# A change to a kernel

A Trainium2 kernel in raw Bass. Each change is traced through the code before it is run; then its result is given, and at the end why.

## The inputs

From the reference program:

~~~python
kernel_name = 'mk_macaron_d1_jaxref_r8_7b21a2'
_drawn_inputs = setup_inputs
def setup_inputs(seed: int=0):
    np.random.seed(seed)
    _w = jnp.asarray
    def _L0_attn_setup():
        import jax, jax.numpy as jnp
        import numpy as np
        HIDDEN = 256
        N_HEADS = 16
        N_KV_HEADS = 4
        HEAD_DIM = 128
        THETA = 10000.0
        MASK_NEG = -2.3819763e+38
        def apply_rotary_emb(x, theta=THETA):
            B, S, H, D = x.shape
            half = D // 2
            freqs = 1.0 / theta ** (jnp.arange(0, D, 2, dtype=jnp.float32) / D)
            ang = jnp.arange(S, dtype=jnp.float32)[:, None] * freqs[None, :]
            cos = jnp.cos(ang)[None, :, None, :]
            sin = jnp.sin(ang)[None, :, None, :]
            xf = x.astype(jnp.float32)
            x1, x2 = (xf[..., :half], xf[..., half:])
            real = x1 * cos - x2 * sin
            imag = x1 * sin + x2 * cos
            return jnp.concatenate([real, imag], axis=-1).astype(x.dtype)
        key = jax.random.key(seed)
        k1, k2, k3 = jax.random.split(key, 3)
        B, S = (2, 256)
        lim_qkv = 1.0 / np.sqrt(HIDDEN)
        lim_o = 1.0 / np.sqrt(N_HEADS * HEAD_DIM)
        x = jax.random.normal(k1, (B, S, HIDDEN), dtype=jnp.float32)
        Wqkv = jax.random.uniform(k2, (HIDDEN, (N_HEADS + 2 * N_KV_HEADS) * HEAD_DIM), minval=-lim_qkv, maxval=lim_qkv, dtype=jnp.float32)
        Wo = jax.random.uniform(k3, (N_HEADS * HEAD_DIM, HIDDEN), minval=-lim_o, maxval=lim_o, dtype=jnp.float32)
        return {'x': x, 'Wqkv': Wqkv, 'Wo': Wo}
    _L0_attn_in = _L0_attn_setup()
    def _L0_ffn_setup():
        import jax, jax.numpy as jnp
        import numpy as np
        B, T, D, F, E, K = (2, 128, 256, 96, 16, 2)
        key = jax.random.key(seed)
        k0, k1, k2, k3, k4 = jax.random.split(key, 5)
        scale = 0.02
        return {'x': jax.random.normal(k0, (B, T, D), dtype=jnp.float32), 'router_w': jax.random.normal(k1, (D, E), dtype=jnp.float32) * scale, 'gate_w': jax.random.normal(k2, (E, D, F), dtype=jnp.float32) * scale, 'up_w': jax.random.normal(k3, (E, D, F), dtype=jnp.float32) * scale, 'down_w': jax.random.normal(k4, (E, F, D), dtype=jnp.float32) * scale}
    _L0_ffn_in = _L0_ffn_setup()
    _d = {'L0_attn_x': _L0_attn_in['x'], 'L0_attn_Wqkv': _L0_attn_in['Wqkv'], 'L0_attn_Wo': _L0_attn_in['Wo'], 'L0_ffn_router_w': _L0_ffn_in['router_w'], 'L0_ffn_gate_w': _L0_ffn_in['gate_w'], 'L0_ffn_up_w': _L0_ffn_in['up_w'], 'L0_ffn_down_w': _L0_ffn_in['down_w']}
    _x0 = _d['L0_attn_x']
    _d['L0_attn_x'] = jax.random.normal(jax.random.fold_in(jax.random.key(seed), 1), (4, 512, 256), dtype=_x0.dtype)
    del _x0
    return _d
def setup_inputs(seed=0):
    import zlib
    import numpy as np
    out = dict(_drawn_inputs(seed))
    spreads = {}
    factors = {'L0_ffn_router_w': 8.0,
     'L0_ffn_gate_w': 7.789,
     'L0_ffn_up_w': 7.719,
     'L0_ffn_down_w': 7.69}
    for name, (base, spread) in spreads.items():
        noise = np.random.default_rng([zlib.crc32(name.encode()), seed]).standard_normal(out[name].shape)
        drawn = base * np.exp(spread * noise) if base else spread * noise
        out[name] = jnp.asarray(drawn.astype(out[name].dtype))
    for name, factor in factors.items():
        out[name] = (out[name] * factor).astype(out[name].dtype)
    return out
~~~

## The kernel

This version passes the check below. Parts that the changes do not touch are left out, as marked.

~~~python
from contextlib import ExitStack
import concourse.bass as bass
import numpy as np
from concourse import mybir
F32 = mybir.dt.float32
F32R = mybir.dt.float32r
BF16 = mybir.dt.bfloat16
I32 = mybir.dt.int32
U32 = mybir.dt.uint32
ALU = mybir.AluOpType
ACT = mybir.ActivationFunctionType
AX_X = mybir.AxisListType.X
P = 128
EPS = 1e-5
TOP = 3.4028234e38
class Pool:
    def __init__(self, z, p, n, b0, b1, tiles, halves):
        self.p, self.n, self.b0, self.b1, self.tiles, self.halves = p, n, b0, b1, tiles, halves
        self.nt = (b1 - b0) * z.T
        self.t0 = b0 * z.T
        self.nh = self.nt // 2
        self.pairs = 2 * self.nt * P
        self.tokens = n * z.N + self.t0
        self.nr = 2 * self.nt
        self.ns = self.nr + z.E - 1
        self.end = tiles + self.ns
class Sizes:
    def __init__(self, x, wqkv, wo, router, gate):
        self.B, self.S, self.D = x
        self.E, _, self.F = gate
        self.T = self.S // P
        self.K = self.D // P
# ... lines 33 to 35 left out
        self.N = self.B * self.T
# ... lines 37 to 40 left out
def build(nc, A, z):
    with ExitStack() as ctx:
        program(nc, A, z, ctx)
def program(nc, A, z, ctx):
    B, S, D, E, F, T, K, G, KV, N = z.B, z.S, z.D, z.E, z.F, z.T, z.K, z.G, z.KV, z.N
    pools = []
    for n, b0, b1 in ((0, 0, 1), (0, 1, B), (1, 0, B - 1), (1, B - 1, B)):
        before = pools[-1] if pools else None
        pools.append(Pool(z, len(pools), n, b0, b1, before.end if before else 0,
                          before.halves + before.nh if before else 0))
    MT = max(q.nt for q in pools)
    NFIRST = pools[1].end
    def sb(name, shape, dt, at=ctx):
        return at.enter_context(nc.sbuf_tensor("sb_" + name, shape, dt))
    def sem(name):
        return ctx.enter_context(nc.semaphore(name))
    with ExitStack() as own:
        wF_raw = sb("wF_raw", [P, 40, 512], F32, own)
        wA_raw = sb("wA_raw", [P, 40, 512], F32, own)
    with ExitStack() as own:
        wF_mask = sb("wF_mask", [P, 40, 1024], BF16, own)
    def routing(at, name):
        nt = MT if name == "C" else N
        return {
            "L": sb("L" + name, [P, MT * E], F32, at),
# ... lines 66 to 69 left out
            "lm": sb("lm" + name, [P, 5 if name == "C" else 7, MT], F32, at),
        }
    def placing(at, name):
        return {
            "lg": sb("lg" + name, [P, 3, MT * E], F32, at),
            "mb": sb("mb" + name, [P, 2, MT * E], BF16, at),
            "cb": sb("cb" + name, [P, 2 * P + MT * E + T * E], BF16, at),
            "ex": sb("ex" + name, [P, 7, E], F32, at),
            "exi": sb("exi" + name, [P, 2, E], I32, at),
            "pf": sb("pf" + name, [P, 2, MT], F32, at),
# ... lines 80 to 91 stand in the diff
    x = sb("x", [P, B, T, D], F32)
    xf = sb("xf", [P, K, S], F32)
    work = sb("work", [P, T * D], F32)
    ident = sb("ident", [P, P], F32)
    wgt = sb("wgt", [P, N], F32)
    pos = sb("pos", [P, 2, N], I32)
    tab = sb("tab", [P, 4], I32)
    exponent = sb("exponent", [P, N], F32)
# ... lines 100 to 104 left out
    with ExitStack() as own:
        xT = sb("xT", [P, 2, K * P], F32, own)
        sg = sb("sg", [P, 2, F], F32, own)
        hT = sb("hT", [P, 2, P], F32, own)
        O = routing(own, "O")
        O.update(placing(own, "O"))
# ... lines 111 to 113 left out
    ropeB = sb("ropeB", [P, 2, S], F32)
    cos = sb("cos", [P, S], F32)
    sin = sb("sin", [P, S], F32)
    nmax = sb("nmax", [P, 2, G], F32)
# ... lines 118 to 127 stand in the diff
    x_in = [sem(f"x_in{b}") for b in range(B)]
    w_hi = sem("w_hi")
    w_lo = sem("w_lo")
    ident_in = sem("ident_in")
# ... lines 132 to 135 left out
    out_done = sem("out_done")
# ... lines 137 to 155 left out
    first_in = [sem(f"first_in{r}") for r in range(FR)]
    second_set = sem("second_set")
    scattered = [sem(f"scattered{p}") for p in range(4)]
    xg_in = [sem(f"xg_in{r}") for r in range(XR)]
# ... lines 160 to 162 left out
    silu_done = sem("silu_done")
    h_done = sem("h_done")
    ht_ps = sem("ht_ps")
    ht_done = sem("ht_done")
# ... lines 167 to 172 stand in the diff
    a0T_done = sem("a0T_done")
    ax_hi = sem("ax_hi")
    ax_lo = sem("ax_lo")
    axn_done = sem("axn_done")
# ... lines 177 to 209 left out
    KCOL, VCOL, VALUES = G, G + 1, G + 2
# ... lines 211 to 253 left out
    def group_order(engine, g, table=None, first=False):
        out, due = [], carried.get((engine, g - 1), [])
        for item in (table or ORDER)[engine].split():
# ... lines 257 to 259 left out
            due = [(wait - 1, w) for wait, w in due]
            if what == "recip":
                out += [("ln", k, step) for step in (LN_FIRST if first else LN_AT).get(k, ())]
            if g == LN_GROUP and what in ("J", "Ja", "Jd") and n == VALUES:
                due = [(after, (what, k, -1 - kk)) for kk, after in enumerate(AX_AFTER[what])]
            out += [w for wait, w in due if wait == 0]
            due = [(wait, w) for wait, w in due if wait > 0]
        carried[engine, g] = due
        return out
    AX_AFTER = {"J": (3, 7), "Ja": (2, 5), "Jd": (2, 6)}
# ... lines 270 to 272 left out
    order = [(k, n) for g in range(KV) for w, k, n in group_order("pe", g) if w == "J"]
# ... lines 274 to 284 left out
    def counts_of(b, k, col, counts):
        return counts or [JB[i] * b + v for i, v in enumerate(task_count(k, col))]
    def values_use(g):
        if g == 0:
            return G + 2
        n = next(n for n, (k, c) in enumerate(order) if c == VALUES and k // T == g - 1)
# ... lines 291 to 326 left out
    def qkv_w(g, col, k, part):
        at = (col % 2) * D + k * P
        return wA[:, 2 * (3 * g + col // 2) + part, at:at + P]
    def wo_w(g, h, part):
        hq = G * g + h
        at = (hq % 2) * D
        return wA[:, 2 * (z.UQ + hq // 2) + part, at:at + D]
    SCALE = -float(P) ** -0.5
    def mask_slots(n):
        at = (EVEN, ODD)[n] + 3
# ... lines 337 to 345 left out
    wF_flat = wF_raw[:].rearrange("p a c -> p (a c)")
    wA_flat = wA_raw[:].rearrange("p a c -> p (a c)")
    GU_AT, DN_AT = (0, 12 * 512), (12 * 512, EVEN * 512)
    def gu_w(n, at, width):
        return (wF_flat, wA_flat)[n][:, bass.ds(at + GU_AT[n], width)]
    def dn_w(n, at, width):
        return wF_flat[0:F, bass.ds(at + DN_AT[n], width)]
# ... lines 353 to 366 stand in the diff
        return xf[:].rearrange("p k s -> p (k s)")[:, t * D:(t + 1) * D]
    ROUTE = [O, O, C, O]
    def logit_row(q, t):
        if q.p == 2:
            return ROUTE[q.p]["L"][:, t * E:(t + 1) * E]
        return ps[:, logit_bank(q, t // 2), t * E:(t + 1) * E]
    def top_value(q, t):
        return ROUTE[q.p]["lg"][:, 0, 8 * t:8 * t + 8]
    def top_index(q, t):
        return ROUTE[q.p]["lg"][:, 0, 8 * MT + 8 * t:8 * MT + 8 * t + 8].bitcast(U32)
    def value_of(q, k):
        return ROUTE[q.p]["lg"][:, 0, 0:8 * q.nt].rearrange("p (t c) -> p t c", c=8)[:, :, k]
    def index_of(q, k):
        return ROUTE[q.p]["lg"][:, 0, 8 * MT:8 * MT + 8 * q.nt].bitcast(U32).rearrange("p (t c) -> p t c", c=8)[:, :, k]
    def plane(q, i):
        return ROUTE[q.p]["lg"][:, i - 1, 0:q.nt * E].rearrange("p (e t) -> p e t", e=E)
    def per_token(q, name, i):
        return ROUTE[q.p][name][:, i, 0:q.nt]
    def row_weights(q):
        return rows_of(q)[:, :, D:D + 1].rearrange("p j o -> p (j o)")
    def gap(q, i):
        return per_token(q, "lm", (5 if q.p == 0 else 3) + i)
    def onehot(q, i):
        return ROUTE[q.p]["mb"][:, i, 0:q.nt * E]
    def router_w(q, k):
        return ROUTE[q.p]["cf"][:, k * E:(k + 1) * E]
    def rising(q):
        return ROUTE[q.p]["cf"][:, K * E:(K + 1) * E]
    def slot_index(q):
        return ROUTE[q.p]["cf"][:, (K + 1) * E:(K + 1) * E + 1]
    def upper(q):
        return ROUTE[q.p]["cb"][:, 0:P]
    def ones(q):
        return ROUTE[q.p]["cb"][:, P:2 * P]
    def resets(q):
        at = 2 * P if q.nt == MT else 2 * P + MT * E
        return ROUTE[q.p]["cb"][:, at:at + q.nt * E]
# ... lines 404 to 406 left out
    ONE_YBANK = pools[1].tiles + 21
# ... lines 408 to 420 left out
        at = t * E if q.p == 2 else (2 * h + t) * E
        return ps[:, logit_bank(q, h), at:at + P].rearrange("p (o e) -> p o e", e=E)
    def ranks_at(q):
        return ps[:, rank_bank(q), MT * E:MT * E + q.nt * E]
    def counts_at(q):
        return ps[:, rank_bank(q), 2 * MT * E:2 * MT * E + E]
# ... lines 427 to 434 left out
    def y_bank(s):
        return YBANKS[s % 2] if s >= pools[2].tiles or s < ONE_YBANK else YBANKS[0]
    def y_at(s):
        return ps[:, y_bank(s), 0:D]
    def unit(u):
        return wA[:, 2 * u], wA[:, 2 * u + 1], wA_raw[:, 2 * u + 1]
    GU_PARTS, DN_PARTS = 4, 2
# ... lines 442 to 449 left out
    def spread(items, extra, start=0.0, end=1.0):
        items = list(items)
        L = len(items)
        at = [int(L * (start + (end - start) * j / max(len(extra), 1))) for j in range(len(extra))]
        for j, (a, e) in enumerate(zip(at, extra)):
# ... lines 455 to 459 left out
    def turn_of(engine, b):
        out = []
        for g in range(1, KV + 1):
            items = group_order(engine, g, first=b == 0)
# ... lines 464 to 472 left out
            if (b, g) in GATHERS and engine == "pool":
                items = spread(items, [("gather", 0, j) for j in GATHERS[b, g]], 0.0, 0.5 if g == 1 else 1.0)
            if (b, g) == (0, 1) and engine in ("act", "dve"):
                items = spread(items, [("weights", 0, u) for u in range(LATE, z.UA)], *SPLIT_LATE[engine])
            if b == B - 2 and g == KV:
                items = third_pool(engine, g - KV, items)
                if engine == "pool":
# ... lines 480 to 486 stand in the diff
        "act": {0: [(0, 0.4, range(0, 8))], 1: [(0.13, 0.28, range(12, 16))]},
        "dve": {0: [(0.73, 0.74, range(0, 2)), (0.87, 0.89, range(2, 4)), (0.92, 0.98, range(4, 6))], 1: [(0.48, 0.86, range(12, 19))], 2: [(0.17, 0.4, range(20, 22))]},
        "pool": {2: [(0.29, 1, range(0, 8))], 3: [(0, 1, range(8, 2 * 12))]},
    }
# ... lines 491 to 510 left out
    def third_pool(engine, g, items):
        due = [(int(len(items) * (start + (end - start) * j / len(steps))), n)
               for start, end, steps in SHARES[engine].get(g, []) for j, n in enumerate(steps)]
        out, after = [], AFTER[engine].get(g, {})
        for at, (what, k, n) in enumerate(items):
            out += [("third", 0, step) for place, step in due if place == at]
            out.append((what, k, n))
            step = after.get(f"{what},{k - (g or KV) * T},{n}")
            if step is not None:
                out.append(("third", 0, step))
        return out + [("third", 0, step) for place, step in due if place >= len(items)]
# ... lines 522 to 528 left out
    def steps(n):
        first, second = pools[2 * n:2 * n + 2]
        for i in range(-2, first.ns + second.ns + 2):
            q, at = (first, i) if i < first.ns else (second, i - first.ns)
            yield q, at, first.tiles + i
    def has_tile(n, at):
        return pools[2 * n].tiles <= at < pools[2 * n + 1].end
    def pool_of(at):
        return next(q for q in pools if at < q.end)
# ... lines 538 to 543 stand in the diff
        return 16 * (s // RING + 1)
    def last_in(r, end):
        return max(s for s in range(end) if s % RING == r)
    LOAD_FROM, SPLIT_FROM, LATE = 1, 9, z.UA - 2
# ... lines 548 to 553 left out
    def pair(n, j):
        if n == 1:
            return divmod(j, 2)
        b, r = divmod(j, 2 * T)
        k, t = divmod(r, T)
        return b * T + t, k
    def gathers_of(q):
# ... lines 561 to 567 stand in the diff
    NORMS += [C["rs"][:, :, 0:T], O["rs"][:, :, 0:T]]
    NORMS = list(enumerate(NORMS))
    chain = {"n": 0, "norms": 0}
    block = ctx.enter_context(nc.Block())
    def gate_up_weights(engine, n):
        width = E * z.GU // GU_PARTS
        for i in range(GU_PARTS):
            engine.dma_start((wF_flat, wA_flat)[n][:, GU_AT[n] + i * width:GU_AT[n] + (i + 1) * width],
                             A["wgu"][:, i * width:(i + 1) * width]).then_inc(w_in[n], 16)
    def down_weights(engine, n):
        width = E * D // DN_PARTS
        for i in range(DN_PARTS):
            engine.dma_start(wF_flat[0:F, DN_AT[n] + i * width:DN_AT[n] + (i + 1) * width],
                             A["wdn"][:, i * width:(i + 1) * width]).then_inc(w_in[n], 16)
    @block.sync
    def _(sp):
        def router_constants(q):
            sp.dma_start(ROUTE[q.p]["cf"][:], A["cf"]).then_inc(cf_in, 16)
        def rank_constants(q):
            sp.dma_start(ROUTE[q.p]["cb"][:], A["cb"]).then_inc(cb_in, 16)
        def load_tile(q, s):
            at = q.tiles + s
            if s == 0:
                sp.wait_ge(tab_done, q.p + 1)
            e = nc.values_load(tab[s:s + 1, q.p:q.p + 1], engines=[mybir.EngineType.SP], min_val=max(s - q.nr + 1, 0),
                               max_val=min(s, E - 1),
                               skip_runtime_bounds_check_because="an expert's first visit comes after its number of visits")
            if s == 0:
                sp.wait_ge(scattered[q.p], 16 * q.nt * (1 if q.n == 0 else 2))
            if at >= XR:
                sp.wait_ge(y_evac, at - XR + 1)
            sp.dma_start(tile_at(q, at), xs[q.p][bass.ds(e * -P + s * P, P), :]).then_inc(xg_in[at % XR], 16)
        def store_tile(q, s):
# ... lines 601 to 606 stand in the diff
            loads = [(first, s) for s in range(first.ns)] + [(second, s) for s in range(second.ns)]
            out = 0
# ... lines 609 to 620 stand in the diff
            sp.dma_start(x[:, b], A["x"][b]).then_inc(x_in[b], 16)
            if b == 0:
                sp.dma_start(ident[:], A["ident"]).then_inc(ident_in, 16)
                router_constants(pools[0])
                rank_constants(pools[0])
        gate_up_weights(sp, 0)
        down_weights(sp, 0)
        tiles(pools[0], pools[1], lambda: mask(0), pools[0].ns + 1)
        mask(1)
        for r in range(RING):
            sp.wait_ge(y_out[r], stored(last_in(r, NFIRST)))
        for u in range(LATE, z.UA):
            sp.dma_start(unit(u)[2], A["wattn"][u]).then_inc(raw_in[u], 16)
        sp.wait_ge(proj_done, projected(0))
        router_constants(pools[2])
        sp.wait_ge(proj_done, projected(1))
        rank_constants(pools[2])
        sp.wait_ge(proj_done, projected(KV - 1))
        gate_up_weights(sp, 1)
        sp.wait_ge(pv_done, (B - 1) * PB + tiles_before(LAST_GROUP))
        down_weights(sp, 1)
        sp.wait_ge(wo_done, (G // 2) * ((B - 1) * UB + 2 * T))
        def last_constants():
            sp.wait_ge(pt_done, B * PB)
# ... lines 645 to 653 stand in the diff
        sp.wait_ge(out_done, 16 * (B - 1 + T))
    @block.scalar
    def _(act):
        def load_unit(u):
            act.dma_start(unit(u)[2], A["wattn"][u]).then_inc(raw_in[u], 16)
# ... lines 659 to 662 left out
        def normalise(q, j):
            mv_q, rs_q = ROUTE[q.p]["mv"][:, 4], ROUTE[q.p]["rs"][:, 1]
            t = q.t0 + j
# ... lines 666 to 684 left out
        def gap_tanh(q):
            act.wait_ge(gap_done, q.p + 1)
            nc.scalar.activation(gap(q, 1), gap(q, 0), ACT.Tanh, scale=-0.5).then_inc(gtanh_done, 1)
# ... lines 688 to 693 left out
        def h_copy(s):
            act.wait_ge(ht_ps, s + 1)
            if s >= 2:
                act.wait_ge(y_ps, s - 1)
# ... lines 698 to 709 left out
        def experts(n):
            for q, i, at in steps(n):
# ... lines 712 to 721 left out
                elif at == 0:
                    act.dma_start(cos[:], A["cos"]).then_inc(tab_in, 16)
                elif at == 2:
                    act.dma_start(sin[:], A["sin"]).then_inc(tab_in, 16)
# ... lines 726 to 760 left out
        def rope_hi(b, k, col, counts=None):
# ... lines 762 to 767 left out
            first, dst, part = (first_k(g), k_at(g, 0), slice(0, S)) if col == KCOL else \
# ... lines 769 to 771 left out
        def exp(b, k, h):
# ... lines 773 to 775 left out
            own = prob[k % 2][:, h, 0:(i + 1) * P]
# ... lines 777 to 839 left out
    def _(dve):
        def link(ins):
            ins.then_inc(stat_step, 1)
            chain["n"] += 1
            dve.wait_ge(stat_step, chain["n"])
        def step(ins):
            ins.then_inc(stat_step, 1)
            chain["n"] += 1
# ... lines 848 to 860 left out
        def rsqrt_start(m, q):
            v, y = q[:, 0], q[:, 1]
            settle()
            nc.vector.scalar_tensor_tensor(q[:, 0], m[:, 3], 1.0 / D, m[:, 4], ALU.mult, ALU.add).then_inc(var_done, 1)
# ... lines 865 to 878 left out
        def rsqrt_end(m, q):
            nc.vector.scalar_tensor_tensor(m[:, 4], m[:, 0], -1.0, q[:, 1], ALU.mult, ALU.mult).then_inc(ln_done, 1)
        def rows(q, first, last):
# ... lines 882 to 884 left out
            for j in range(first, last):
                t = q.t0 + j
                at = t if q.p == 1 else j
                nc.vector.tensor_scalar(row(q, j), x[:, t // T, t % T], r["mv"][:, 0, at:at + 1], r["rs"][:, 1, at:at + 1],
                                        ALU.subtract, ALU.mult).then_inc(xn_done[0 if q.p == 1 else q.p], 1)
        def lcopy(q, h):
            dve.wait_ge(logit_done, q.halves + h + 1)
            nc.vector.tensor_copy(ROUTE[q.p]["L"][:, 2 * h * E:2 * (h + 1) * E], logits_at(q, h)).then_inc(lcopy_done, 1)
        def find_top(q, first, last):
# ... lines 894 to 900 left out
            for t in range(first, last):
# ... lines 902 to 905 left out
                else:
                    step(ins)
        def pick(q, k):
            a = rising(q).rearrange("p (e o) -> p e o", o=1).broadcast_to([P, E, q.nt])
            b = index_of(q, k).rearrange("p (o t) -> p o t", o=1).broadcast_to([P, E, q.nt])
            step(nc.vector.tensor_tensor(plane(q, 2 + k), a, b, ALU.is_equal))
            step(nc.vector.tensor_scalar(per_token(q, "lm", k), index_of(q, k), float(P), None, ALU.mult))
        def route(q, part):
# ... lines 914 to 916 left out
            elif part == 3:
                settle()
                nc.vector.tensor_tensor(gap(q, 0), value_of(q, 1), value_of(q, 0), ALU.subtract).then_inc(gap_done, 1)
# ... lines 920 to 924 left out
            else:
# ... lines 926 to 929 left out
                link(nc.vector.tensor_tensor(onehot(q, 0).rearrange("p (e t) -> p e t", e=E), plane(q, 2), plane(q, 3),
                                             ALU.add))
                nc.vector.tensor_tensor_scan(onehot(q, 1), resets(q), onehot(q, 0), 0.0, ALU.mult, ALU.add)\
                  .then_inc(onehot_done, 1)
        def places(q, part):
            r = ROUTE[q.p]
            end, count, first = (r["ex"][:, i] for i in (1, 4, 5))
            place = r["L"][:, 0:q.nt * E]
            if part == 0:
                dve.wait_ge(rank_done, q.p + 1)
                link(nc.vector.tensor_copy(count, counts_at(q)))
                link(nc.vector.tensor_tensor_scan(end, count, count, 0.0, ALU.add, ALU.max))
                link(nc.vector.tensor_tensor(first, end, count, ALU.subtract))
            elif part == 1:
                nc.vector.scalar_tensor_tensor(
                    place.rearrange("p (e t) -> p e t", e=E),
                    first.rearrange("p (e o) -> p e o", o=1).broadcast_to([P, E, q.nt]), 1.0,
                    ranks_at(q).rearrange("p (e t) -> p e t", e=E), ALU.mult, ALU.add).then_inc(rank_read, 1)
                dve.wait_ge(rank_read, q.p + 1)
            elif part == 2:
                at = 0 if q.p == 2 else q.t0
                for k in range(2):
                    link(nc.vector.tensor_tensor(plane(q, 1), plane(q, 2 + k), place.rearrange("p (e t) -> p e t", e=E),
                                                 ALU.mult))
                    link(nc.vector.tensor_reduce(per_token(q, "pf", k), turned(plane(q, 1)), AX_X, ALU.add))
                    nc.vector.tensor_copy(r["to"][:, k, at:at + q.nt], per_token(q, "pf", k)).then_inc(to_done, 1)
                nc.vector.tensor_tensor(pos[:, :, q.t0:q.t0 + q.nt], r["pf"][:, :, 0:q.nt], r["lm"][:, 0:2, 0:q.nt], ALU.add)\
# ... lines 957 to 959 left out
        def visits(q):
            r = ROUTE[q.p]
            scratch, first = r["ex"][:, 3], r["ex"][:, 5]
            link(nc.vector.tensor_scalar(r["exi"][:, 0], first, float(q.pairs - 1), None, ALU.min))
            link(nc.vector.tensor_scalar(r["exi"][:, 1], r["exi"][:, 0], 7, None, ALU.logical_shift_right))
            link(nc.vector.scalar_tensor_tensor(scratch, r["exi"][:, 1], slot_index(q), rising(q), ALU.subtract, ALU.add))
            link(nc.vector.tensor_scalar(scratch, scratch, 0.0, None, ALU.is_le))
            link(nc.vector.tensor_reduce(r["cnt"][:, 0:1], scratch, AX_X, ALU.add))
            nc.vector.tensor_scalar(tab[:, q.p:q.p + 1], r["cnt"][:, 0:1], -1.0, None, ALU.add).then_inc(tab_done, 1)
# ... lines 969 to 978 stand in the diff
            nc.vector.tensor_tensor(rest, raw, hi.bitcast(F32), ALU.subtract).then_inc(w_lo, 1)
        def h(s):
# ... lines 981 to 992 stand in the diff
                dve.wait_ge(acc_in[t], accumulated(1))
                norm_stats(stats, 0, t, t)
            if i == 19:
                mean_start(stats, mv)
# ... lines 997 to 999 left out
            if i in (21, 22):
                for t in range(2 * (i - 21), 2 * (i - 20)):
                    ins = nc.vector.tensor_scalar(a0_row(t), x[:, 0, t], mv[:, 0, t:t + 1], rs[:, 1, t:t + 1],
                                                  ALU.subtract, ALU.mult)
                ins.then_inc(axn_done, 1)
            elif i == 25:
                for kk in range(K):
                    dve.wait_ge(ax_hi, kk + 1)
                    nc.vector.tensor_tensor(xl_at(kk), ps[:, A0BANKS[kk]], xh_at(kk).bitcast(F32), ALU.subtract)\
# ... lines 1009 to 1018 left out
        def last_pool(i):
# ... lines 1020 to 1032 left out
                route(q, 0)
            elif 12 <= i < 18:
                route(q, i - 11)
            elif i == 19:
                shares(q)
# ... lines 1038 to 1045 stand in the diff
                if has_tile(n, at):
                    h(at)
                if q.p == 2 and i == 0:
                    x_add(B - 1, UB - 1, 2)
# ... lines 1050 to 1057 left out
                if q.p == 1:
                    first_norm(i)
                    do(0, BESIDE["dve"].get(i - q.ns, []))
                elif q.p == 2:
                    last_pool(i)
                elif q.p == 3 and ADD_FROM <= i:
                    gather_add(i - ADD_FROM)
        def gather_add(j):
            t, k = pair(1, j)
            xs_t = x[:, t // T, t % T]
# ... lines 1068 to 1076 stand in the diff
            if n < 2:
                if n == 0:
                    dve.wait_ge(proj_done, projected(0))
                    dve.wait_ge(xadd_done, G * UB * (B - 1))
# ... lines 1081 to 1102 left out
        def early_norm(b, n):
# ... lines 1104 to 1114 left out
            else:
                own = slice(b * T, (b + 1) * T)
                nc.vector.scalar_tensor_tensor(early[:, 0, own], mv[:, 0], -1.0, rs[:, 1], ALU.mult, ALU.mult)
                nc.vector.tensor_copy(early[:, 1, own], rs[:, 1]).then_inc(ln_done, 1)
        def task(b, k, col, counts=None):
# ... lines 1120 to 1122 left out
            if col < 0:
                dve.wait_ge(proj_act, c[0] + 1)
                nc.vector.tensor_tensor(xl_at(-1 - col), ps[:, bank], xh_at(-1 - col).bitcast(F32), ALU.subtract)\
                  .then_inc(proj_dve, 1)
                return
            if col == VALUES:
                dve.wait_ge(proj_act, c[0] + 1)
                nc.vector.tensor_tensor(v_at(g, 1), ps[:, bank], v_at(g, 0).bitcast(F32), ALU.subtract).then_inc(proj_dve, 1)
# ... lines 1131 to 1135 left out
            nc.vector.scalar_tensor_tensor(xf[:, rope_slot(col)], ps[:, bank], 1.0 if col == KCOL else SCALE, cos[:],
                                           ALU.mult, ALU.mult).then_inc(proj_dve, 1)
        def rope_lo(r):
            dve.wait_ge(q_hi, r + 1)
            hi, lo = (k_at(0, q) if FIRST[r] == KCOL else q_at(0, FIRST[r], q) for q in (0, 1))
            part = slice(0 if FIRST[r] == KCOL else P, S)
            nc.vector.tensor_tensor(lo[:, part], xf[:, r % 2, part], hi[:, part].bitcast(F32), ALU.subtract)\
# ... lines 1143 to 1158 left out
        def pt_los(b, k, j):
# ... lines 1160 to 1162 left out
            nc.vector.tensor_tensor(pT_at(tb, 1), ps[:, TBANK + tb % 2], pT_at(tb, 0).bitcast(F32), ALU.subtract).then_inc(pt_lo, 1)
# ... lines 1164 to 1168 left out
        def a_los(b, k):
            dve.wait_ge(a_hi, b * UB + k + 1)
            nc.vector.tensor_tensor(a_at(k, 1), ps[:, OBANK], a_at(k, 0).bitcast(F32), ALU.subtract).then_inc(a_lo, 1)
        def x_add(b, k, h):
# ... lines 1173 to 1179 left out
            nc.vector.scalar_tensor_tensor(x[:, b, i], ps[:, wo_bank(b, k, h // 2), at:at + D], rinv[:, k % 4, h:h + 1],
                                           x[:, b, i], ALU.mult, ALU.add).then_inc(xadd_done, 1)
# ... lines 1182 to 1217 left out
        def sort_norm(q):
            m, s = (O[name][:, :, q.t0:q.t0 + q.nt] for name in ("mv", "rs"))
# ... lines 1220 to 1223 left out
            mean_start(O["stats"][:, q.t0:q.t0 + q.nt], m)
# ... lines 1225 to 1228 left out
        def second_norm():
            m, s = (O[name][:, :, T:N] for name in ("mv", "rs"))
# ... lines 1231 to 1237 left out
        for part in (4, 5, 6):
# ... lines 1239 to 1241 left out
        for part in range(3):
# ... lines 1243 to 1247 left out
        for part in (3, 4, 5, 6):
            route(pools[1], part)
        shares(pools[1])
        for part in range(3):
# ... lines 1252 to 1258 left out
        for j in range(pools[3].ns + 2 - ADD_FROM, 2 * N):
            gather_add(j)
    @block.gpsimd
    def _(pool):
# ... lines 1263 to 1265 left out
        def place_of(q, k, t):
            t += 0 if q.p == 2 else q.t0
            return bass.IndirectOffsetOnAxis(ap=ROUTE[q.p]["to"][:, k, t:t + 1], axis=0)
        def scatter(q, n, k):
            if n == 0 and k == 0:
                pool.wait_ge(weight_done, q.p + 1)
# ... lines 1272 to 1279 stand in the diff
            parts = (range(0, q.nt // 2), range(q.nt // 2, q.nt))
            pool.wait_ge(to_done, 2 * q.p + 1)
            pool.wait_ge(weight_done, q.p + 1)
            for part, rows in enumerate(parts):
                for t in rows:
# ... lines 1285 to 1288 left out
                    nc.gpsimd.indirect_dma_start(out=xs[q.p][:], out_offset=place_of(q, 0, t), in_=rows_of(q)[:, t],
                                                 in_offset=None).then_inc(first_in[2 * q.p + part], 16)
            for part, rows in enumerate(parts):
                pool.wait_ge(first_in[2 * q.p + part], 16 * len(rows))
                own = slice(rows.start, rows.stop)
                nc.gpsimd.tensor_copy(row_weights(q)[:, own], wgt[:, q.t0 + rows.start:q.t0 + rows.stop]).then_inc(second_set, 1)
                pool.wait_ge(second_set, 2 * q.p + part + 1)
                pool.wait_ge(to_done, 2 * q.p + 2)
# ... lines 1297 to 1302 stand in the diff
            if j == gathers_of(q)[0]:
                pool.wait_ge(pos_done, q.p + 1)
# ... lines 1305 to 1318 stand in the diff
                                         compute_op=ALU.add).then_inc(acc_in[t], 16)
        def rope(b, k, col, counts=None):
            if col < 0 or col == VCOL:
                return
# ... lines 1323 to 1325 left out
            nc.gpsimd.tensor_tensor(ropeB[:, slot], ropeB[:, slot], sin[:], ALU.mult).then_inc(rope_mul, 1)
            pool.wait_ge(rope_mul, c[1] + 1)
            pool.wait_ge(proj_dve, c[2] + 1)
            nc.gpsimd.tensor_tensor(xf[:, slot], xf[:, slot], ropeB[:, slot], ALU.add).then_inc(rope_sum, 1)
        def rope_lo(b, k, col, counts=None):
# ... lines 1331 to 1334 left out
            part = slice(0 if col == KCOL else P, S)
            nc.gpsimd.tensor_tensor(lo[:, part], xf[:, rope_slot(col), part], hi[:, part].bitcast(F32), ALU.subtract)\
              .then_inc(q_lo, 1)
        def do(b, items):
            for what, k, n in items:
# ... lines 1340 to 1343 left out
                elif what == "gather":
                    gather(0, n)
                elif what == "power":
                    power(*NORMS[n])
                elif what == "third":
                    scatter(pools[2], *divmod(n, 2))
# ... lines 1350 to 1355 left out
        for j in gathers_of(pools[0]):
            gather(0, j)
        power(*NORMS[2])
        pool.wait_ge(tab_in, 32)
        for r in range(G + 1):
            rope(0, -1, FIRST[r], counts=first_counts(r))
        do(0, spread(head_of("pool"), [("gather", 0, j) for j in range(2 * T, 3 * T)], 0.55, 1.0))
        for b in range(B - 1):
# ... lines 1364 to 1375 stand in the diff
            return nc.tensor.matmul(out, lhsT, rhs, start=start, stop=stop)
        third = {"logits": 0, "ranks": 0}
        def logit_transposes(q, h):
            at = q.halves + h
# ... lines 1380 to 1394 left out
        def logits(q, h):
# ... lines 1396 to 1399 left out
            for t in range(2):
                for k in range(K):
                    columns = router_w(q, k).rearrange("p (o e) -> p o e", o=1).broadcast_to([P, P // E, E])
# ... lines 1403 to 1419 left out
        def expert_of(q, s):
            return nc.values_load(tab[s:s + 1, q.p:q.p + 1], engines=[mybir.EngineType.PE], min_val=max(s - q.nr + 1, 0),
                                  max_val=min(s, E - 1),
                                  skip_runtime_bounds_check_because="an expert's first visit comes after its number of visits")
        def tile_transposes(q, s):
            pe.wait_ge(xg_in[s % XR], loaded(s))
            for k in range(K):
                ins = nc.tensor.transpose(x_at(s)[:, k * P:(k + 1) * P], tile_at(q, s)[:, k * P:(k + 1) * P], ident[:])
# ... lines 1428 to 1439 left out
        def down(q, s, e):
# ... lines 1441 to 1447 left out
            if s >= 2:
                pe.wait_ge(y_evac, s - 1 if y_bank(s) != y_bank(s - 1) else s)
            mm(y_at(s), hT[0:F, s % 2], dn_w(q.n, e * D, D), True, True).then_inc(y_ps, 1)
        def beside(q, i):
            if q.p == 1 and i - q.ns in BESIDE["pe"]:
                do(0, BESIDE["pe"][i - q.ns])
            elif q.p == 1 and i == 23:
                pe.wait_ge(axn_done, 2)
                pe.wait_ge(y_evac, ONE_YBANK)
# ... lines 1457 to 1580 left out
        def project(b, k, half):
            g = (k // T) % KV
            pe.wait_ge(a_lo, b * UB + k + 1)
            if b == 0 and k == 0 and half == 0:
                pe.wait_ge(y_evac, NFIRST)
# ... lines 1586 to 1643 left out
def layouts(L0_attn_x, L0_attn_Wqkv, L0_attn_Wo, L0_ffn_router_w, L0_ffn_gate_w, L0_ffn_up_w, L0_ffn_down_w):
# ... lines 1645 to 1649 left out
    B, S, D, T, K, H, KV, G, E, F, N = z.B, z.S, z.D, z.T, z.K, z.H, z.KV, z.G, z.E, z.F, z.N
# ... lines 1651 to 1661 left out
    rising = np.tile(np.arange(E, dtype=f), (P, 1))
# ... lines 1663 to 1688 left out
~~~

## The check

Each version is built for the chip and then run in the instruction-level simulator with its race detector on. The run must end, and the outputs must be finite and agree with the reference within bounds. A version can fail by a data race, a semaphore race, a deadlock, NaN or inf, wrong values, a read of memory that it has not written, or a refusal by the build. The simulator fills memory that was never written with NaN and refuses most reads of bytes that still belong to an earlier tile.

## Change 1, to the kernel above

~~~diff
--- before.py
+++ after.py
@@ -80,12 +80,12 @@
             "cnt": sb("cnt" + name, [P, 2], F32, at),
             "to": sb("to" + name, [P, 2, MT if name == "C" else N], I32, at),
         }
-    RW = D + 1
+    RW = D + 1, D + 2
     with ExitStack() as own:
         sb("wF_below", [P, 40, 512], F32, own)
         lxC = sb("lxC", [P, 1, 512], F32, own)
         C = routing(own, "C")
-        rowC = sb("rowC", [P, MT, RW], F32, own)
+        rowC = sb("rowC", [P, MT, RW[1]], F32, own)
         C.update(placing(own, "C"))
     wF = sb("wF", [P, 40, 512], F32R)
     wA = sb("wA", [P, 40, 512], F32R)
@@ -118,10 +118,10 @@
     ssum = sb("ssum", [P, 2, G], F32)
     rinv = sb("rinv", [P, 4, G], F32)
     ps = ctx.enter_context(nc.psum_tensor("ps", [P, 8, 512], F32))
-    xs = [nc.dram_tensor(f"xs{n}", (pools[n].pairs, RW), F32) for n in range(2)]
-    xs += [xs[1], xs[0]]
-    ys = [nc.dram_tensor(f"ys{q.p}", (q.ns * P, D), F32) for q in pools]
-    RING, XR, FR, GR = 8, 10, 4, 16
+    RING, XR, FR, GR, ZR = 8, 10, 4, 4, 12
+    xs = [nc.dram_tensor(f"xs{n}", (q.pairs, RW[q.n]), F32) for n, q in enumerate(pools)]
+    ys = [nc.dram_tensor(f"ys{q.p}", (q.ns * P, D), F32) for q in pools[0:2]]
+    results = nc.dram_tensor("results", ((2 * N + ZR) * P, D), F32)
     PART_ROWS = [q.nt // 2 for q in pools[0:2] for _ in range(2)]
     w_in = [sem(f"w_in{n}") for n in range(2)]
     raw_in = [sem(f"raw_in{u}") for u in range(z.UA)]
@@ -167,6 +167,7 @@
     y_ps = sem("y_ps")
     y_evac = sem("y_evac")
     y_out = [sem(f"y_out{r}") for r in range(RING)]
+    sent = [sem(f"sent{r}") for r in range(ZR)]
     acc_in = [sem(f"acc_in{t}") for t in range(N)]
     gat_in = [sem(f"gat_in{r}") for r in range(GR)]
     gadd_done = sem("gadd_done")
@@ -353,14 +354,14 @@
     def tile_at(q, s):
         r = s % XR
         if r >= 7:
-            return work[:, (r - 7) * RW:(r - 6) * RW]
+            return work[:, (r - 7) * RW[q.n]:(r - 6) * RW[q.n]]
         flat, base = ((wF_flat, 20 * 512), (wA_flat, 27 * 512))[q.n]
-        return flat[:, base + r * RW:base + (r + 1) * RW]
+        return flat[:, base + r * RW[q.n]:base + (r + 1) * RW[q.n]]
     def rows_of(q):
         if q.p == 2:
             return rowC[:]
-        flat, at = (wF_flat, 24 * 512 + q.t0 * RW) if q.n == 0 else (wA_flat, 24 * 512)
-        return flat[:, at:at + q.nt * RW].rearrange("p (j c) -> p j c", c=RW)
+        flat, at = (wF_flat, 24 * 512 + q.t0 * RW[0]) if q.n == 0 else (wA_flat, 24 * 512)
+        return flat[:, at:at + q.nt * RW[q.n]].rearrange("p (j c) -> p j c", c=RW[q.n])
     def row(q, j):
         return rows_of(q)[:, j, 0:D]
     def a0_row(t):
@@ -480,7 +481,7 @@
                     items = spread(items, [("power", 0, 2 * B)], 0.8, 0.85)
             out += items
         return out
-    RESULTS_LEFT = 20
+    ROWS_AFTER = 21
     EARLY_ROWS = 8
     SHARES = {
         "pe": {},
@@ -538,6 +539,32 @@
     def yo(s):
         at = 36 * 512 + (s % RING) * D
         return wA_flat[:, at:at + D]
+    def result_at(s):
+        r = (s - NFIRST) % ZR
+        flat, at = (wA_flat, 36 * 512 + r * D) if r < RING else (wF_flat, 8 * 512 + (r - RING) * D)
+        return flat[:, at:at + D]
+    def result_sent(s):
+        return 16 * ((s - NFIRST) // ZR + 1)
+    def last_sent(r, end):
+        return max(s for s in range(NFIRST, end) if (s - NFIRST) % ZR == r)
+    STEP = 128 * P
+    MS = max(q.ns for q in pools)
+    AT = 32 * 512
+    counting, dump, marks, near, target, share, spot, owner, seen = (
+        slice(AT + a, AT + b) for a, b in ((0, 3 * E), (480, 480 + ZR), (64, 64 + 2 * MS),
+                                           (160, 160 + 2 * ZR), (200, 200 + ZR), (220, 220 + N), (300, 300 + MS), (350, 350 + MS), (512, 512 + MS * E)))
+    def mark(q, s):
+        at = marks.start + (q.p - 2) * MS + s
+        return wF_flat[:, at:at + 1]
+    def near_at(s, i, width=1):
+        at = near.start + 2 * ((s - NFIRST) % ZR) + i
+        return wF_flat[:, at:at + width]
+    def dump_at(s):
+        at = dump.start + (s - NFIRST) % ZR
+        return wF_flat[:, at:at + 1]
+    def target_at(s):
+        at = target.start + (s - NFIRST) % ZR
+        return wF_flat[:, at:at + 1].bitcast(I32)
     def loaded(s):
         return 16 * (s // XR + 1)
     def stored(s):
@@ -561,7 +588,7 @@
         return range(2 * q.t0, 2 * (q.t0 + q.nt))
     def accumulated(k):
         return 16 * (k + 1)
-    ADD_FROM = 7
+    ADD_FROM = 18
     def gathered(j):
         return wF_flat[:, (j % GR) * D:(j % GR + 1) * D]
     NORMS = [O["rs"][:, :, pools[p].t0:pools[p].t0 + pools[p].nt] for p in (0, 1)] + [rs[:]] * (2 * B - 2)
@@ -601,6 +628,17 @@
             at = q.tiles + s
             sp.wait_ge(y_evac, at + 1)
             sp.dma_start(ys[q.p][s * P:(s + 1) * P, :], yo(at)).then_inc(y_out[at % RING], 16)
+        def load_results(q):
+            for r in range(ZR):
+                sp.wait_ge(sent[r], result_sent(last_sent(r, q.end)))
+            for j in gathers_of(q):
+                t, k = pair(1, j)
+                if j >= GR:
+                    sp.wait_ge(gadd_done, j - GR + 1)
+                sp.dma_start(gathered(j), results[(k * N + t) * P:(k * N + t + 1) * P, :]).then_inc(gat_in[j % GR], 16)
+        def store_batch(b):
+            sp.wait_ge(gadd_done, 2 * T * (b + 1))
+            sp.dma_start(A["out"][b], x[:, b]).then_inc(out_done, 16)
         def mask(n):
             sp.dma_start(mask_slots(n), A["mask"]).then_inc(mask_in[n], 16)
         def tiles(first, second, then, at):
@@ -609,12 +647,12 @@
             for m, (q, s) in enumerate(loads):
                 if m == at:
                     then()
-                due = first.ns - RING if m == first.ns else m - XR + 1
+                due = 0 if first.n == 1 else first.ns - RING if m == first.ns else m - XR + 1
                 while out < due:
                     store_tile(*loads[out])
                     out += 1
                 load_tile(q, s)
-            while out < len(loads):
+            while out < len(loads) and first.n == 0:
                 store_tile(*loads[out])
                 out += 1
         for b in range(B):
@@ -645,9 +683,11 @@
             router_constants(pools[3])
             rank_constants(pools[3])
         tiles(pools[2], pools[3], last_constants, XR)
-        for b in range(B - 1):
-            sp.wait_ge(gadd_done, 2 * T * (b + 1))
-            sp.dma_start(A["out"][b], x[:, b]).then_inc(out_done, 16)
+        load_results(pools[2])
+        for b in range(B - 2):
+            store_batch(b)
+        load_results(pools[3])
+        store_batch(B - 2)
         for t in range(T):
             sp.wait_ge(gadd_done, 2 * T * (B - 1) + 2 * (t + 1))
             sp.dma_start(A["out"][B - 1][:, t], x[:, B - 1, t]).then_inc(out_done, 16)
@@ -969,10 +1009,46 @@
         def shares(q):
             dve.wait_ge(gtanh_done, q.p + 1)
             tanh = gap(q, 1)
-            step(nc.vector.tensor_scalar(row_weights(q), tanh, 0.25, 0.25, ALU.mult, ALU.add))
+            if q.n == 1:
+                own = per_token(q, "pf", 0)
+                other = per_token(q, "pf", 1)
+                link(nc.vector.tensor_scalar(own, rising(q)[:, q.t0:q.t0 + q.nt], float(P), slot_index(q), ALU.mult, ALU.add))
+                link(nc.vector.tensor_scalar(other, own, float(N * P), None, ALU.add))
+                for k, token in enumerate((own, other)):
+                    step(nc.vector.scalar_tensor_tensor(
+                        rows_of(q)[:, :, D + k:D + k + 1].rearrange("p j o -> p (j o)"), per_token(q, "lm", k), float(STEP // P),
+                        token, ALU.mult, ALU.add))
+            else:
+                step(nc.vector.tensor_scalar(row_weights(q), tanh, 0.25, 0.25, ALU.mult, ALU.add))
             nc.vector.tensor_scalar(wgt[:, q.t0:q.t0 + q.nt], tanh, -0.25, 0.25, ALU.mult, ALU.add)\
               .then_inc(weight_done, 1)
             settle()
+        def tile_marks(q):
+            r = ROUTE[q.p]
+            count, value = wF_flat[:, counting], r["ex"][:, 3]
+            if q.p == 2:
+                for i in range(3):
+                    step(nc.vector.tensor_scalar(count[:, i * E:(i + 1) * E], rising(q), float(i * E), None, ALU.add))
+                for i in range(ZR):
+                    step(nc.vector.tensor_scalar(wF_flat[:, dump][:, i:i + 1], slot_index(q), float((2 * N + i) * P), None,
+                                                 ALU.add))
+            step(nc.vector.tensor_scalar(wF_flat[:, share][:, q.t0:q.t0 + q.nt], gap(q, 1), 0.25, 0.25, ALU.mult, ALU.add))
+            link(nc.vector.scalar_tensor_tensor(value, r["exi"][:, 1], 1.0, rising(q), ALU.mult, ALU.add))
+            passed = wF_flat[:, seen][:, 0:q.ns * E].rearrange("p (s e) -> p s e", e=E)
+            own = wF_flat[:, marks.start + (q.p - 2) * MS:marks.start + (q.p - 2) * MS + q.ns]
+            link(nc.vector.tensor_tensor(passed, count[:, 0:q.ns].rearrange("p (s o) -> p s o", o=1).broadcast_to([P, q.ns, E]),
+                                         value.rearrange("p (o e) -> p o e", o=1).broadcast_to([P, q.ns, E]), ALU.is_ge))
+            link(nc.vector.tensor_reduce(own, passed, AX_X, ALU.add))
+            at, holder = wF_flat[:, spot][:, 0:q.ns], wF_flat[:, owner][:, 0:q.ns]
+            link(nc.vector.tensor_tensor(at, count[:, 0:q.ns], own, ALU.subtract))
+            link(nc.vector.tensor_scalar(at, at, float(P), slot_index(q), ALU.mult, ALU.add))
+            link(nc.vector.tensor_scalar(value, r["ex"][:, 1], -float(P), None, ALU.add))
+            link(nc.vector.tensor_tensor(passed, at.rearrange("p (s o) -> p s o", o=1).broadcast_to([P, q.ns, E]),
+                                         value.rearrange("p (o e) -> p o e", o=1).broadcast_to([P, q.ns, E]), ALU.is_ge))
+            link(nc.vector.tensor_reduce(holder, passed, AX_X, ALU.add))
+            link(nc.vector.scalar_tensor_tensor(at, holder, 1.0, own, ALU.add, ALU.not_equal))
+            link(nc.vector.tensor_scalar(own, own, float(STEP), -float(STEP), ALU.mult, ALU.add))
+            link(nc.vector.scalar_tensor_tensor(own, at, -64.0 * STEP, own, ALU.mult, ALU.add))
         def weights_low(u):
             hi, rest, raw = unit(u)
             dve.wait_ge(w_hi, u + 1)
@@ -981,12 +1057,19 @@
             dve.wait_ge(silu_done, s + 1)
             nc.vector.tensor_tensor(sg[:, s % 2], sg[:, s % 2], gu_ps(s)[:, F:2 * F], ALU.mult).then_inc(h_done, 1)
         def evacuate(q, s):
+            if q.n == 1:
+                if s - NFIRST >= ZR:
+                    dve.wait_ge(sent[(s - NFIRST) % ZR], result_sent(s - ZR))
+                link(nc.vector.tensor_scalar(near_at(s, 0, 2).bitcast(I32), tile_at(q, s)[:, D:D + 2], mark(q, s - q.tiles),
+                                             None, ALU.subtract))
+                near_0, near_1 = (near_at(s, i).bitcast(U32) for i in range(2))
+                nc.vector.scalar_tensor_tensor(target_at(s), near_0, dump_at(s), near_1, ALU.min, ALU.min)
+                dve.wait_ge(y_ps, s + 1)
+                nc.vector.tensor_copy(result_at(s), y_at(s)).then_inc(y_evac, 1)
+                return
             dve.wait_ge(y_ps, s + 1)
             if s >= RING:
                 dve.wait_ge(y_out[s % RING], stored(s - RING))
-            if q.n == 1:
-                nc.vector.tensor_copy(yo(s), y_at(s)).then_inc(y_evac, 1)
-                return
             nc.vector.tensor_scalar(yo(s), y_at(s), tile_at(q, s)[:, D:D + 1], None, ALU.mult).then_inc(y_evac, 1)
         def first_norm(i):
             for t in {16: (0, 1), 17: (2,), 18: (3,)}.get(i, ()):
@@ -1038,8 +1121,12 @@
                 places(q, 0)
             elif 20 <= i < 23:
                 places(q, i - 19)
+            elif i == 26:
+                tile_marks(q)
         def experts(n):
             for q, i, at in steps(n):
+                if q.p == 2 and i == -2:
+                    tile_marks(q)
                 if q.p == 2 and i == 0:
                     x_add(B - 1, UB - 1, 0)
                     x_add(B - 1, UB - 1, 1)
@@ -1068,9 +1155,8 @@
             dve.wait_ge(gat_in[j % GR], 16 * (j // GR + 1))
             if k == 1:
                 dve.wait_ge(gadd_done, j)
-            q = pools[2] if t < pools[3].t0 else pools[3]
-            share = wgt[:, t:t + 1] if k else row_weights(q)[:, t - q.t0:t - q.t0 + 1]
-            nc.vector.scalar_tensor_tensor(xs_t, gathered(j), share, xs_t, ALU.mult, ALU.add).then_inc(gadd_done, 1)
+            part = wgt[:, t:t + 1] if k else wF_flat[:, share][:, t:t + 1]
+            nc.vector.scalar_tensor_tensor(xs_t, gathered(j), part, xs_t, ALU.mult, ALU.add).then_inc(gadd_done, 1)
         def third(n):
             q, r = pools[2], C
             m, s = r["mv"][:, :, 0:T], r["rs"][:, :, 0:T]
@@ -1272,8 +1358,6 @@
                 pool.wait_ge(to_done, 2 * q.p + 2)
                 pool.wait_ge(xt_ps, NFIRST)
                 pool.wait_ge(xn_done[q.p], q.nt)
-            elif q.p == 3 and n > 0 and k == 0:
-                pool.wait_ge(y_evac, q.tiles - RESULTS_LEFT + 2 * n)
             nc.gpsimd.indirect_dma_start(out=xs[q.p][:], out_offset=place_of(q, k, n), in_=rows_of(q)[:, n],
                                          in_offset=None).then_inc(scattered[q.p], 16)
         def scatter_parts(q):
@@ -1297,6 +1381,10 @@
                 for t in rows:
                     nc.gpsimd.indirect_dma_start(out=xs[q.p][:], out_offset=place_of(q, 1, t), in_=rows_of(q)[:, t],
                                                  in_offset=None).then_inc(scattered[q.p], 16)
+        def send(s):
+            pool.wait_ge(y_evac, s + 1)
+            nc.gpsimd.indirect_dma_start(out=results[:], out_offset=bass.IndirectOffsetOnAxis(ap=target_at(s), axis=0),
+                                         in_=result_at(s), in_offset=None).then_inc(sent[(s - NFIRST) % ZR], 16)
         def gather(n, j):
             t, k = pair(n, j)
             q = next(q for q in pools if q.n == n and j in gathers_of(q))
@@ -1305,14 +1393,6 @@
                 for r in range(RING):
                     pool.wait_ge(y_out[r], stored(last_in(r, q.end)))
             where = bass.IndirectOffsetOnAxis(ap=pos[:, k, t:t + 1], axis=0)
-            if n == 1:
-                if q.p == 2:
-                    pool.wait_ge(y_evac, pools[3].tiles + min(j + 1, pools[3].ns - 1))
-                if j >= GR:
-                    pool.wait_ge(gadd_done, j - GR + 1)
-                nc.gpsimd.indirect_dma_start(out=gathered(j), out_offset=None, in_=ys[q.p][:],
-                                             in_offset=where).then_inc(gat_in[j % GR], 16)
-                return
             if k == 1:
                 pool.wait_ge(acc_in[t], accumulated(0))
             nc.gpsimd.indirect_dma_start(out=x[:, t // T, t % T], out_offset=None, in_=ys[q.p][:], in_offset=where,
@@ -1364,12 +1444,12 @@
             do(b, turn_of("pool", b))
         do(B - 1, tail_of("pool"))
         power(*NORMS[2 * B + 1])
-        for n in range(pools[3].nt):
-            for k in range(2):
-                scatter(pools[3], n, k)
-        for q in pools[2:4]:
-            for j in gathers_of(q):
-                gather(1, j)
+        for s in range(NFIRST, pools[3].end):
+            send(s)
+            if s == NFIRST + ROWS_AFTER:
+                for n in range(pools[3].nt):
+                    for k in range(2):
+                        scatter(pools[3], n, k)
     @block.tensor
     def _(pe):
         def mm(out, lhsT, rhs, start, stop):
~~~

### Trace

1. The hunks in order.
- `RW` becomes a pair (257, 258), and `rowC` grows to 258 columns.
- `GR` goes from 16 to 4 and `ZR=12` is new. `xs` is one tensor per pool, `ys` exists for pools 0 and 1 only, and `results` is ((32+12)*128, 256).
- Semaphores `sent[12]` are added.
- `tile_at` and `rows_of` take a per-half stride.
- `result_at`, `target_at`, `near_at`, `dump_at` and `mark` are new, with scratch in wF from word 32*512.
- `ADD_FROM` goes from 7 to 18.
- SP gains `load_results` and `store_batch`, and second-half tile stores go.
- DVE: `shares` writes two tags per row, `tile_marks` is new, and `evacuate` computes scatter targets.
- Pool: the n=1 gathers go. `send` is added, with pool 3's scatters after s = 62+21 = 83.

2. Sizes. B=4, T=4, E=16, D=256, N=16. Pool 2 has nt 12, ns 39, tiles 62 to 100. Pool 3 has nt 4, ns 23, tiles 101 to 123. NFIRST=62, MS=39.

3. Does the wider stride overlap anything?
- Tiles n=1: wA 13824 + 7*258 = 15630, below 18432.
- Pool 3 rows: 12288 + 1032 = 13320, below 13824.
- `work` needs 3*258 = 774 of 1024.
- `rowC` grows 48 bytes, which is small.
- The load moves [P,258] from a 258-wide `xs`, so shapes agree.

4. Do the scratch pieces overlap each other? Offsets from AT: counting 0–48, marks 64–142, near 160–184, target 200–212, share 220–236, spot 300–339, owner 350–389, dump 480–492, seen 512–1136. They are disjoint, and the end, word 17520, is inside 20480.

5. Do the scratch or wF results meet live data?
- `gathered` is now words 0–1024, and results r=8..11 take 4096–5120.
- Down weights for n=1 sit at `EVEN*512`, and the value of EVEN is left out. `mask(0)` is loaded at EVEN+3 one load after SP has waited for `scattered[1]`. That suits a place among the freed rows (slots 24 to 32), but does not prove it.
- Results are copied only after `y_ps`, hence after PE's attention work. `tile_marks` of pool 2 runs at i == -2, before the last `x_add`, so its safety rests on the hidden slot map. This place stays open.

6. Is the tag arithmetic right?
- `lm` holds e*128; times `STEP // P` = 128 it gives e*16384. The token is t*128+p, plus 2048 for the second choice. `rising` over t0..t0+nt gives 0..11, then 12..15.
- In `tile_marks`, `value` is block(first)+e, the first visit of expert e. `own` counts those ≤ s, so it is e+1. `at` = (s-own)*128+p is position minus 128, compared with end-128, so `holder` is the expert owning that row.
- If holder+1 equals own, the mark is e*STEP; otherwise it is (e-64)*STEP.

7. Can a wrong target win?
- Owned row: the matching tag gives 0..4095. The other tag differs by at least 16384 - 2048 upward, or is negative and huge as U32. The dump is 4096..5631. Two `min` pick the match.
- Unowned row: both differences are about 49*16384 or more, so the dump wins.
- Magnitudes stay near 1.3 million, under 2^24, and the Trainium skill's VectorE page puts fp32 exactness there. The huge U32 value may round without harm. Every pair gets exactly one target, so `results` rows 0..4095 are all written once.

8. Which pool reaches `evacuate` at the boundary? The caller is left out. If tile 100 arrives with q = pool 3, `mark(q, -1)` is marks+39-1 = 38, pool 2's last mark. Either caller is right.

9. Does `evacuate` read the tile before it has landed? It reads columns D:D+2 before `dve.wait_ge(y_ps, s + 1)`. `h(s)` has `dve.wait_ge(silu_done, s + 1)`, behind PE's transposes, which wait `xg_in`. The call order of `h` and `evacuate` is hidden, but y of s needs h of s. The next load waits `y_evac`, raised after the read.

10. Ring reuse. s=62..73 use the ring without waiting. s=74 waits `sent[0]` >= 16; s=123 (r=1) waits 16*((111-62)//12+1) = 80. `near` is linked before the min. `target` is written before the copy that raises `y_evac` on the same FIFO engine, and Pool waits s+1. Increments of one `sent[r]` are separated by this chain, so no wait is met by a mixture.

11. Can Pool and DVE block each other? After send(83), Pool waits for pool 3's `weight_done`, `to_done` and `xn_done`. DVE runs `shares` at i=19 and `places` up to i=22. DVE stalls on an unsent ring slot only at s=96, about i=35. Pool is free by then.

12. SP and `gather_add`.
- The last load, tile 123, waits y_evac 114, i.e. pool 3's tile 12; DVE first blocks in `gather_add` at i=18. `load_results(pools[2])` then needs sends below 101 only.
- j>=4 waits gadd_done j-3, and DVE takes j=0..6 in the loop, then 7..31. `store_batch` 0 and 1 need 8 and 16, and j=23 needs 20 first. `load_results(pools[3])` waits all sends, whose evacuations are on DVE before j=24.
- Seven stores match `16 * (B - 1 + T)`. No cycle.

13. DRAM ordering. Pool 3's sends may be in flight while SP reads pool 2's rows of `results`. Those rows are for other tokens: t<12 against t>=12 or the dump. Two sends write different rows; the dump is separate per ring slot. The bytes never meet, provided accesses are compared by the addresses actually used. Parallel scatters into `xs` already need that.

14. Temporaries. `shares` uses `pf`, which `places` part 2 rewrites later in pool 3. `lm` is ready by i=17. Pool 2's order in `third` is left out. `tile_marks` of pool 3 at i=26 follows `places` at 22, and precedes its first evacuation at about i=39. The call of `visits`, which writes `exi`, is in left-out lines.

15. Operand legality. `scalar_tensor_tensor` with U32 tensors, an fp32 pointer and an I32 output converts per stream. The I32 index feeds the scatter. All operands are SBUF and span the same partitions. The removed n=1 gathers were the users of `pos` there; nothing printed still waits on the removed stores.

16. Weighing. No printed line gives a fault. The riskiest new access is the early tag read in `evacuate`, closed by `dve.wait_ge(silu_done, s + 1)`; next are the unseen wF slot map and the concurrent `results` traffic. The forecast is a pass, with a data race as the main alternative.

Verdict before the run: it passes the check (chance of passing: 75 in 100).

### Result

The version passed the check.

## Why change 1 passed

A near version failed with a data race:

~~~text
RaceCondition: Single-core race (core 0)
WRITE(results) without proper synchronization with prior op WRITE(results) that updates sent0 to 16, but this WRITE only waited on sent0 >= 0. Both are SDMA packets (numbered per (queue, engine) ring, over the whole run, in the order their producers registered them): prior is packet #88 on SWDGE queue 0 (qPoolDynamic) engine 0; current is packet #89 on SWDGE queue 0 (qPoolDynamic) engine 8: different SDMA engines of one queue, and nothing but a waited semaphore orders packets across engines. Remedy: wait the earlier DMA's semaphore before issuing the later one, or keep every packet of one dest [cut]
[cut]
~~~

From that version to this one:

~~~diff
--- before.py
+++ after.py
@@ -119,8 +119,8 @@
     rinv = sb("rinv", [P, 4, G], F32)
     ps = ctx.enter_context(nc.psum_tensor("ps", [P, 8, 512], F32))
+    RING, XR, FR, GR, ZR = 8, 10, 4, 4, 12
     xs = [nc.dram_tensor(f"xs{n}", (q.pairs, RW[q.n]), F32) for n, q in enumerate(pools)]
     ys = [nc.dram_tensor(f"ys{q.p}", (q.ns * P, D), F32) for q in pools[0:2]]
-    results = nc.dram_tensor("results", ((2 * N + 1) * P, D), F32)
-    RING, XR, FR, GR, ZR = 8, 10, 4, 4, 12
+    results = nc.dram_tensor("results", ((2 * N + ZR) * P, D), F32)
     PART_ROWS = [q.nt // 2 for q in pools[0:2] for _ in range(2)]
     w_in = [sem(f"w_in{n}") for n in range(2)]
@@ -551,7 +551,7 @@
     MS = max(q.ns for q in pools)
     AT = 32 * 512
-    counting, dump, offset, marks, near, target, share, seen = (
-        slice(AT + a, AT + b) for a, b in ((0, 3 * E), (3 * E, 3 * E + 1), (3 * E + 1, 3 * E + 2), (64, 64 + 2 * MS),
-                                           (160, 160 + 2 * ZR), (200, 200 + ZR), (220, 220 + N), (512, 512 + MS * E)))
+    counting, dump, marks, near, target, share, spot, owner, seen = (
+        slice(AT + a, AT + b) for a, b in ((0, 3 * E), (480, 480 + ZR), (64, 64 + 2 * MS),
+                                           (160, 160 + 2 * ZR), (200, 200 + ZR), (220, 220 + N), (300, 300 + MS), (350, 350 + MS), (512, 512 + MS * E)))
     def mark(q, s):
         at = marks.start + (q.p - 2) * MS + s
@@ -560,4 +560,7 @@
         at = near.start + 2 * ((s - NFIRST) % ZR) + i
         return wF_flat[:, at:at + width]
+    def dump_at(s):
+        at = dump.start + (s - NFIRST) % ZR
+        return wF_flat[:, at:at + 1]
     def target_at(s):
         at = target.start + (s - NFIRST) % ZR
@@ -1027,5 +1030,7 @@
                 for i in range(3):
                     step(nc.vector.tensor_scalar(count[:, i * E:(i + 1) * E], rising(q), float(i * E), None, ALU.add))
-                step(nc.vector.tensor_scalar(wF_flat[:, dump], slot_index(q), float(2 * N * P), None, ALU.add))
+                for i in range(ZR):
+                    step(nc.vector.tensor_scalar(wF_flat[:, dump][:, i:i + 1], slot_index(q), float((2 * N + i) * P), None,
+                                                 ALU.add))
             step(nc.vector.tensor_scalar(wF_flat[:, share][:, q.t0:q.t0 + q.nt], gap(q, 1), 0.25, 0.25, ALU.mult, ALU.add))
             link(nc.vector.scalar_tensor_tensor(value, r["exi"][:, 1], 1.0, rising(q), ALU.mult, ALU.add))
@@ -1035,5 +1040,14 @@
                                          value.rearrange("p (o e) -> p o e", o=1).broadcast_to([P, q.ns, E]), ALU.is_ge))
             link(nc.vector.tensor_reduce(own, passed, AX_X, ALU.add))
+            at, holder = wF_flat[:, spot][:, 0:q.ns], wF_flat[:, owner][:, 0:q.ns]
+            link(nc.vector.tensor_tensor(at, count[:, 0:q.ns], own, ALU.subtract))
+            link(nc.vector.tensor_scalar(at, at, float(P), slot_index(q), ALU.mult, ALU.add))
+            link(nc.vector.tensor_scalar(value, r["ex"][:, 1], -float(P), None, ALU.add))
+            link(nc.vector.tensor_tensor(passed, at.rearrange("p (s o) -> p s o", o=1).broadcast_to([P, q.ns, E]),
+                                         value.rearrange("p (o e) -> p o e", o=1).broadcast_to([P, q.ns, E]), ALU.is_ge))
+            link(nc.vector.tensor_reduce(holder, passed, AX_X, ALU.add))
+            link(nc.vector.scalar_tensor_tensor(at, holder, 1.0, own, ALU.add, ALU.not_equal))
             link(nc.vector.tensor_scalar(own, own, float(STEP), -float(STEP), ALU.mult, ALU.add))
+            link(nc.vector.scalar_tensor_tensor(own, at, -64.0 * STEP, own, ALU.mult, ALU.add))
         def weights_low(u):
             hi, rest, raw = unit(u)
@@ -1050,5 +1064,5 @@
                                              None, ALU.subtract))
                 near_0, near_1 = (near_at(s, i).bitcast(U32) for i in range(2))
-                nc.vector.scalar_tensor_tensor(target_at(s), near_0, wF_flat[:, dump], near_1, ALU.min, ALU.min)
+                nc.vector.scalar_tensor_tensor(target_at(s), near_0, dump_at(s), near_1, ALU.min, ALU.min)
                 dve.wait_ge(y_ps, s + 1)
                 nc.vector.tensor_copy(result_at(s), y_at(s)).then_inc(y_evac, 1)
~~~

`send` issues indirect writes into one `results` tensor, up to twelve in flight, each `sent[r]` reused only after a wait. So two sends within that window must never name the same row.

Two things could break this. Rows that the visited expert does not own need somewhere to go: `dump_at(s)` gives each ring slot its own 128 rows, and `evacuate` waits `sent` before a slot returns. Also, every row carries both its token's tags. A row owned by another expert, whose token's other choice is the visited expert e, would match e and name a target that the owning tile also writes. `holder`, `ALU.not_equal` and the `-64.0 * STEP` term push both tags past the dump, so such a row goes there.

The near version had one dump block and no owner test. Its error is a `results` write against a prior one on `sent0`, waited only `sent0 >= 0`. The message does not name the rows. Likely the pair is a double target: the packets sit on engines 0 and 8, which suggests different partitions, while the shared dump row 4096+p always comes from partition p. Either repair alone is not run. The deciding rule stands in the message and the DMA page: only a waited semaphore orders packets across engines.

On a chip. No chip run of this version is shown, and a pass in the simulator leaves that open.

The trace in hindsight. The forecast was right. Steps 6, 7 and 13 decided it: the owner comparison, one target per pair, and separate dump rows per slot. Step 7 states that unowned rows go to the dump but never says why the test is needed: the token's other tag may name the visited expert. Step 16 ranked the early tag read as riskiest, while the near run points at the `results` targets. Steps 5, 8, 9, 11 and 14 leaned on left-out lines (EVEN, callers, `third`, the `visits` call). The pass settles, for the simulator, step 5's open slot map and step 13's proviso on address comparison.

To carry over. When gathers become overlapping scatters into one DRAM tensor, check that no two sends in flight can name the same row, including discarded rows and rows that a tile holds but its expert does not own.
